# A change to a kernel

A Trainium2 kernel in raw Bass. Each change is traced through the code before it is run; then its result is given, and at the end why.

## The inputs

The reference program's inputs, by name, type and shape:

~~~text
L0_attn_x: float32 [4, 512, 128]
L0_attn_W_dq: float32 [64, 128]
L0_attn_W_uq: float32 [128, 64]
L0_attn_W_dkv: float32 [64, 128]
L0_attn_W_uk: float32 [128, 64]
L0_attn_W_uv: float32 [128, 64]
L0_attn_W_o: float32 [128, 128]
L0_ffn_router_w: float32 [128, 8]
L0_ffn_w0_kernel: float32 [8, 128, 688]
L0_ffn_w1_kernel: float32 [8, 128, 688]
L0_ffn_wo_kernel: float32 [8, 688, 128]
L1_attn_Wq: float32 [128, 128]
L1_attn_Wk: float32 [128, 128]
L1_attn_Wv: float32 [128, 128]
L1_attn_Wo: float32 [128, 128]
L1_attn_bo: float32 [128]
L1_ffn_Wr1: float32 [128, 32]
L1_ffn_br1: float32 [32]
L1_ffn_Wr2: float32 [32, 8]
L1_ffn_br2: float32 [8]
L1_ffn_Ws1: float32 [128, 512]
L1_ffn_bs1: float32 [512]
L1_ffn_Ws2: float32 [512, 128]
L1_ffn_bs2: float32 [128]
L1_ffn_We1: float32 [8, 128, 512]
L1_ffn_be1: float32 [8, 512]
L1_ffn_We2: float32 [8, 512, 128]
L1_ffn_be2: float32 [8, 128]
~~~

## The kernel

This version passes the check below. Parts that the changes do not touch are left out, as marked.

~~~python
from contextlib import ExitStack
import concourse.bass as bass
from concourse import mybir
F32 = mybir.dt.float32
F32R = mybir.dt.float32r
BF16 = mybir.dt.bfloat16
ALU = mybir.AluOpType
ACT = mybir.ActivationFunctionType
AX = mybir.AxisListType.X
P = 128
BATCH, SEQ, C = 4, 512, 128
TOK = BATCH * SEQ
TILES = TOK // P
QT = SEQ // P
BLOCKS = TOK // 512
EPS = 1e-5
G, E = 8, 8
GTOK = TOK // G
CAP = (int(2.0 * GTOK / E) + 3) // 4 * 4
HID0 = 688
HCH = -(-HID0 // P)
HP = 8 * -(-HID0 // (8 * HCH))
HSZ = [min(HP, HID0 - HP * c) for c in range(HCH)]
SLOTS = E * CAP
EP = SLOTS // P
HID1 = 512
ICH = HID1 // P
E1 = E + 1
RH = C // 4
NH = 16
HD = C // NH
KVL = 64
QUADS = NH // 4
UNITS = BATCH * QUADS
SCALE = float(HD) ** -0.5
NEG = -1e30
MROW = 3 * HD
MAX_ORDER = [(qt, r) for r in range(4) for qt in (QT - 1, 0, QT - 2, 1)]
VW = 32
CONST_PARTS = [("ident", P), ("iota", SLOTS), ("upper", P), ("mask_qk", P), ("mask_kq", P),
               ("sel", E * P), ("rev", E), ("slot0", E), ("q_lo", 1), ("k_lo", 1), ("k_one", 1)]
CONST_AT = {}
CONST_N = 0
for _name, _n in CONST_PARTS:
    CONST_AT[_name] = (CONST_N, CONST_N + _n)
    CONST_N += _n
def constants():
    import numpy as np
    t = np.zeros((P, CONST_N), np.float32)
    def part(name):
        a, b = CONST_AT[name]
        return t[:, a:b]
    row = np.arange(P)[:, None]
    col = np.arange(P)[None, :]
    part("ident")[:] = row == col
    part("iota")[:] = np.arange(SLOTS)
    part("upper")[:] = row < col
    part("mask_qk")[:] = np.where(col > row, NEG, 0.0)
    part("mask_kq")[:] = np.where(row > col, NEG, 0.0)
    for e in range(E):
        part("sel")[e, e * P:(e + 1) * P] = 1.0
    part("rev")[:] = E - np.arange(E)
    part("slot0")[:] = CAP * np.arange(E)
    lane = np.arange(P) % 32
    part("q_lo")[:, 0] = np.where(lane // HD == 1, -1.0, 0.0)
    part("k_lo")[:, 0] = np.where(lane // HD == 2, -1.0, np.where((lane == MROW) | (lane == MROW + 1), 1.0, 0.0))
    part("k_one")[:, 0] = np.where((lane == MROW) | (lane == MROW + 1), 1.0, 0.0)
    return t
class Chain:
    def __init__(self, eng, sem):
        self.eng, self.sem, self.n, self.i, self.per = eng, sem, 0, None, 0
    def step(self, ins):
        ins.then_inc(self.sem, 1)
        self.n += 1
        self.eng.wait_ge(self.sem, self.n if self.i is None else self.i * self.per + self.n)
    def loop(self, i, per):
        self.i, self.per, self.start = i, per, self.n
    def end(self, times):
        assert self.n - self.start == self.per, (self.n - self.start, self.per)
        self.n = self.start + times * self.per
        self.i = None
def program(nc, a, const, out):
    ctx = ExitStack()
    with ctx:
        def sb(name, shape, dt=F32):
            return ctx.enter_context(nc.sbuf_tensor(name, shape, dt))
        def sem(name):
            return ctx.enter_context(nc.semaphore(name))
        def sems(phase, names):
            return {n: sem(f"{phase}_{n}") for n in names.split()}
        K = sb("consts", [P, CONST_N])
        def const_part(name):
            lo, hi = CONST_AT[name]
            return K[:, lo:hi]
        IDENT, IOTA, SEL = const_part("ident"), const_part("iota"), const_part("sel")
        REV, SLOT0 = const_part("rev"), const_part("slot0")
        Q_LO, K_LO, K_ONE = const_part("q_lo"), const_part("k_lo"), const_part("k_one")
# ... lines 98 to 103 left out
        X = sb("X", [P, TILES, C])
        normed = sb("normed", [P, 2 * TOK])
        XN = normed[:, 0:TOK].rearrange("p (t c) -> p t c", t=TILES)
        XT = normed[:, TOK:2 * TOK]
# ... lines 108 to 111 left out
        def te(name, dt=F32):
            return sb(name, [P, TILES, E], dt)
        def tt(name):
            return sb(name, [P, TILES])
# ... lines 116 to 138 left out
        d1 = sb("d1", [P, E1, ICH, C])
        eo_f = eo[:, :, :, :].rearrange("p g e c -> p (g e c)")
        h1 = eo_f[0:RH + 1, 0:TOK]
        wpad = sb("wpad", [P, TILES, VW])
        wide_f = wide[:, :, :].rearrange("p t s -> p (t s)")
        def wide_part(k, n):
            return wide_f[:, 1024 * k:1024 * k + n]
        hs = wide_part(0, 2 * ICH * 512).rearrange("p (s c t) -> p s c t", s=2, c=ICH)
        wb = wide_part(4, 2 * 512).rearrange("p (s t) -> p s t", s=2)
        osb1 = wide_part(5, 512)
        wT = wide_part(6, TOK)[0:VW, :]
        awk, at = {}, 0
        for n, rows, cols in (("dq", KVL, C), ("uq", C, KVL), ("dkv", KVL, C), ("uk", C, KVL), ("uv", C, KVL),
                              ("o", C, C), ("q1", C, C), ("k1", C, C), ("v1", C, C), ("o1", C, C),
                              ("uqT", KVL, C), ("woT0", C, C), ("mqT", C, C), ("keffT", KVL, C), ("veff", KVL, C), ("be1_rows", E1 * ICH, P)):
            awk[n] = wide_f[0:rows, at:at + cols]
            at += cols
        uqT, woT0, mqT, keffT, veff, be1_rows = [awk[n] for n in "uqT woT0 mqT keffT veff be1_rows".split()]
        wq_rep = sb("wq_rep", [P, NH, 4, HD])
        wk_rep = sb("wk_rep", [P, NH, 4, HD])
        wv = sb("wv", [C, C])
        wqkv = sb("wqkv", [P, 3 * C])
        woT1 = sb("woT1", [C, C])
        bo_r = sb("bo_r", [1, C])
        qs = [sb(f"qs{n}", [P, SEQ], F32R) for n in range(4)]
        ks = [sb(f"ks{n}", [P, SEQ], F32R) for n in range(4)]
        qk_hi = sb("qk_hi", [P, 2, SEQ], F32R)
        mx = sb("mx", [P, 2, QT, 4])
        nm = sb("nm", [4, 2, SEQ], F32R)
        vtok = XN
        va = [eo_f[:, 512 * n:512 * n + 512].rearrange("p (t r v) -> p t r v", t=QT, r=4) for n in range(4)]
        pt = wide_part(0, 2 * 4 * SEQ).rearrange("p (s r q) -> p s r q", s=2, r=4)
        osb = wide_part(4, SEQ)
        prod = wide_part(0, NH * NH * HD)
        pvp = wide_part(2, 2 * NH * HD * NH).rearrange("p (s x) -> p s x", s=2)
        ei_f = ei[:, :, :, :].rearrange("p e g c -> p (e g c)")
        o_all = ei_f[:, 0:TOK].rearrange("p (t c) -> p t c", t=TILES)
        o_rows = ei_f[:, TOK:2 * TOK].rearrange("p (t c) -> p t c", t=TILES)
        qk_t = eo_f[:, 0:4 * 2 * C].rearrange("p (s c) -> p s c", s=4)
        vT_t = eo_f[:, 1024:1024 + 4 * C].rearrange("p (s d h) -> p s d h", s=4, d=HD)
        sc_t = eo_f[:, 1536:1536 + 4 * NH * NH].rearrange("p (s q k) -> p s q k", s=4, q=NH)
        pr_t = eo_f[:, 2560:2560 + 4 * NH * NH].rearrange("p (s q k) -> p s q k", s=4, q=NH)
        hmax, hsum, hrec = [sb(n, [P, 4, NH]) for n in ("hmax", "hsum", "hrec")]
        pvs = sb("pvs", [P, 2, NH, HD])
        heads_d = nc.dram_tensor("heads_d", (BATCH, NH, SEQ, HD), F32).ap()
        orec = sb("orec", [P, 16])
        otmp = sb("otmp", [P, 16, HD])
        pairs = [ctx.enter_context(nc.psum_tensor(f"banks{n}", [P, 2, 512], F32)) for n in range(4)]
        B = [pairs[n // 2][:, n % 2, :] for n in range(8)]
        x_in, const_in, aw_in, f0_in, f1_in, consts_up, zeros_up, x_out = [
            sem(n) for n in "x_in const_in aw_in f0_in f1_in consts_up zeros_up x_out".split()]
        vec_self, act_self, pool_self = sem("vec_self"), sem("act_self"), sem("pool_self")
        x_done = sem("x_done")
        prep_ps, prep_sb = sem("prep_ps"), sem("prep_sb")
        ln = sems("ln", "var std xn xt_ps xt")
        F0 = ("logits shifted ex m1 p1 m1c p2 gates disp disp_ps ei w_up0 w_up1 up gelu hid down eo cmb "
              "eot_ps eot ct_ps ct out out_free")
        F1 = "ones_row h1_ps h1 logits shifted ex dlt e2 wpad wt_ps wt wb_ps wb up silu hw down osb out out_free"
        AT = ("v_ps v va a_full a_hi a_free qk mx_ps mx nm_hi nm nm_dma st exp pv os heads")
        MX = "qkv_ps qkv sub ex pv_free pv o o_out rows ot_ps ot out_ps"
        PH = [sems("f0a", F0), sems("at0", AT), sems("f0b", F0),
              sems("f1a", F1), sems("at1", MX), sems("f1b", F1)]
# ... lines 201 to 203 left out
        def nm_dmas(eng, s, units):
            for u, j in units:
                eng.wait_ge(s["nm"], u + 1)
                for part in range(2):
                    eng.dma_start(qs[j][MROW + part:MROW + part + 97:32, :].bitcast(F32), nm[:, part, :].bitcast(F32))\
                       .then_inc(s["nm_dma"], 16)
# ... lines 210 to 216 left out
            def load_expert(s, n, e):
                e = bass.ds(e, 1)
                sp.dma_start(w0_s[n][:, :], a["L0_ffn_w0_kernel"][e, :, :].rearrange("e m h -> m (e h)"))\
                  .then_inc(s[f"w_up{n}"], 16)
                sp.dma_start(w1_s[n][:, :], a["L0_ffn_w1_kernel"][e, :, :].rearrange("e m h -> m (e h)"))\
                  .then_inc(s[f"w_up{n}"], 16)
                wo = a["L0_ffn_wo_kernel"][e, :, :].rearrange("e h m -> (e h) m")
                sp.dma_start(wo_s[n][0:HP, 0:HCH - 1, :], wo[0:HP * (HCH - 1), :].rearrange("(c p) m -> p c m", p=HP))\
                  .then_inc(s[f"w_up{n}"], 16)
                sp.dma_start(wo_s[n][0:HSZ[-1], HCH - 1, :], wo[HP * (HCH - 1):HID0, :]).then_inc(s[f"w_up{n}"], 16)
            def experts(s):
                for n in range(2):
                    load_expert(s, n, n)
                with sp.Fori(0, E // 2 - 1) as i:
                    for n in range(2):
                        sp.wait_ge(s["down"], 2 * i + n + 1)
                        load_expert(s, n, 2 * i + n + 2)
            def maxima(s):
                nm_dmas(sp, s, [(0, 0), (1, 1)])
                with sp.Fori(0, 3) as i:
                    nm_dmas(sp, s, [(4 * i + 2 + n, (2 + n) % 4) for n in range(4)])
                nm_dmas(sp, s, [(14, 2), (15, 3)])
            def mixing(s):
                with sp.Fori(0, BATCH) as i:
                    for n in range(4):
                        sp.wait_ge(s["o"], 4 * i + n + 1)
                        sp.dma_start(heads_d[bass.ds(i, 1), :, P * n:P * n + P, :].rearrange("b h p d -> p (b h) d"),
                                     o_all[:, bass.ds(4 * i + n, 1), :].rearrange("p t (h d) -> p (t h) d", h=NH))\
                          .then_inc(s["o_out"], 16)
                    sp.wait_ge(s["o_out"], 64 * i + 64)
                    rows = heads_d[bass.ds(i, 1), :, :, :].rearrange("b h s d -> (b h s d)")
                    sp.dma_start(o_rows[:, bass.ds(4 * i, 4), :], rows.rearrange("(t p c) -> p t c", p=P, c=C))\
                      .then_inc(s["rows"], 16)
# ... lines 250 to 260 left out
        def _(pool):
# ... lines 262 to 268 left out
            def combine_rows(s):
                pool.wait_ge(s["gates"], 1)
                for t in range(TILES):
                    for n, (sl, gate) in enumerate(((slot1, gate1), (slot2, gate2))):
                        ins = pool.tensor_scalar(cmb_tmp[:, n, :], IOTA, sl[:, t:t + 1], gate[:, t:t + 1],
                                                 ALU.is_equal, ALU.mult)
                    ch.step(ins)
                    ins = pool.tensor_tensor(wide[:, t, :], cmb_tmp[:, 0, :], cmb_tmp[:, 1, :], ALU.add)
                    ins.then_inc(s["cmb"], 1)
                    pool.wait_ge(s["cmb"], t + 1)
            def values(s):
                def fill(b, j):
                    pool.tensor_copy(va[j][:, :, :, 0:HD],
                                     vtok[:, bass.ds(4 * b, 4), 4 * HD * j:4 * HD * (j + 1)]
                                     .rearrange("p t (r d) -> p t r d", r=4)).then_inc(s["va"], 1)
                pool.wait_ge(s["v"], 4)
                for j in range(4):
                    ins = pool.memset(va[j][:, :, :, :], 0.0)
                ch.step(ins)
                for j in range(4):
                    pool.memset(va[j][:, :, :, HD:HD + 1], 1.0)
                for j in range(4):
                    fill(0, j)
# ... lines 292 to 295 left out
            def mixing(s):
                def weigh(u, j):
                    pool.wait_ge(s["ex"], u + 1)
                    p4 = pr_t[:, j, :, :].unsqueeze(2).to_broadcast([P, NH, HD, NH])
                    v4 = vT_t[:, j, :, :].unsqueeze(1).to_broadcast([P, NH, HD, NH])
                    pool.tensor_tensor(pvp[:, j % 2, :].rearrange("p (q d k) -> p q d k", q=NH, d=HD), p4, v4, ALU.mult)\
                        .then_inc(s["pv"], 1)
                weigh(0, 0)
                weigh(1, 1)
                with pool.Fori(0, 3) as i:
                    for n in range(4):
                        pool.wait_ge(s["pv_free"], 4 * i + n + 1)
                        weigh(4 * i + n + 2, (n + 2) % 4)
                for u in range(14, TILES):
                    pool.wait_ge(s["pv_free"], u - 1)
                    weigh(u, u % 4)
            def bias_row(s):
                pool.wait_ge(ln["xt"], BLOCKS * s["half"] + 1)
                pool.memset(h1[RH:RH + 1, :], 1.0).then_inc(s["ones_row"], 1)
# ... lines 315 to 321 left out
        def _(act):
            for n, name in (("dq", "L0_attn_W_dq"), ("uq", "L0_attn_W_uq"), ("dkv", "L0_attn_W_dkv"),
                            ("uk", "L0_attn_W_uk"), ("uv", "L0_attn_W_uv"), ("o", "L0_attn_W_o"),
                            ("q1", "L1_attn_Wq"), ("k1", "L1_attn_Wk"), ("v1", "L1_attn_Wv"), ("o1", "L1_attn_Wo")):
                act.dma_start(awk[n], a[name]).then_inc(aw_in, 16)
            act.dma_start(bo_r[:, :], a["L1_attn_bo"].rearrange("(o c) -> o c", o=1)).then_inc(aw_in, 16)
# ... lines 328 to 341 left out
            def norm(s):
                act.wait_ge(ln["var"], s["half"] + 1)
                act.activation(std[:, :], std[:, :], ACT.Sqrt).then_inc(ln["std"], 1)
                for q in range(4):
                    act.wait_ge(ln["xt_ps"], BLOCKS * s["half"] + q + 1)
                    act.activation(XT[:, 512 * q:512 * q + 512], B[q % 2], ACT.Copy).then_inc(ln["xt"], 1)
# ... lines 348 to 386 left out
                with act.Fori(0, BLOCKS) as i:
                    for e in range(E1):
                        if e < E:
                            act.wait_ge(s["wb_ps"], E * i + e + 1)
                            act.activation(wb[:, e % 2, :], B[4 + e % 2], ACT.Copy).then_inc(s["wb"], 1)
                        for c in range(ICH):
                            act.wait_ge(s["up"], E1 * ICH * i + ICH * e + c + 1)
                            act.activation(hs[:, e % 2, c, :], B[c], ACT.Silu, bias=be1c[:, e, c:c + 1])\
                               .then_inc(s["silu"], 1)
            def attention(s):
                norm(s)
                for q in range(4):
                    act.wait_ge(s["v_ps"], q + 1)
                    act.activation(vtok[:, 4 * q:4 * q + 4, :].rearrange("p t c -> p (t c)"), B[2 + q], ACT.Copy)\
                       .then_inc(s["v"], 1)
                def hi(n, k):
                    act.wait_ge(s["a_full"], n + 1)
                    act.activation(qk_hi[:, k, :], B[6], ACT.Identity, bias=(K_ONE if k else 0.0)).then_inc(s["a_hi"], 1)
                def max_hi(n, u, j):
                    act.wait_ge(s["a_full"], n + 1)
                    if not (isinstance(u, int) and u == 0):
                        act.wait_ge(s["nm_dma"], 32 * u)
                    act.activation(nm[:, 0, :], B[6][0:4, :], ACT.Identity, scale=-1.0).then_inc(s["nm_hi"], 1)
                def step(u, j, base, do):
                    n = base
                    for x in range(8):
                        kt, rp = x // 2, x % 2
                        q0 = P * kt
                        act.wait_ge(s["st"], 8 * u + x + 1)
                        act.activation(pt[:, kt % 2, 2 * rp:2 * rp + 2, q0:SEQ], pairs[1 + rp][:, :, q0:SEQ],
                                       ACT.Exp, scale=SCALE).then_inc(s["exp"], 1)
                        if x in (0, 4) and "a" in do:
                            hi(n, x // 4)
                            n += 1
                        if x == 2 and "o" in do:
                            act.wait_ge(s["pv"], u)
                            act.activation(osb, B[7], ACT.Copy).then_inc(s["os"], 1)
                        if x == 2 and "m" in do:
                            max_hi(n, u + 1, (j + 1) % 4)
                            n += 1
                for u in range(3):
                    hi(2 * u, 0)
                    hi(2 * u + 1, 1)
                max_hi(6, 0, 0)
                step(0, 0, 7, "am")
                with act.Fori(0, 3) as i:
                    for n in range(4):
                        step(4 * i + 1 + n, (1 + n) % 4, 10 + 16 * i + 4 * n, "amo")
                step(13, 1, 58, "mo")
                step(14, 2, 60, "mo")
                step(15, 3, 62, "o")
                act.wait_ge(s["pv"], UNITS)
                act.activation(osb, B[7], ACT.Copy).then_inc(s["os"], 1)
            def mixing(s):
                norm(s)
                def evacuate(u, j):
                    act.wait_ge(s["qkv_ps"], u + 1)
                    if not (isinstance(u, int) and u < 4):
                        act.wait_ge(s["pv"], u - 3)
                        act.wait_ge(s["sub"], u - 3)
                    act.activation(qk_t[:, j, :], B[2 + j % 2][:, 0:2 * C], ACT.Copy)
                    act.activation(vT_t[:, j, :, :].rearrange("p d h -> p h d"),
                                   B[2 + j % 2][:, 2 * C:3 * C].rearrange("p (h d) -> p h d", h=NH), ACT.Copy)\
                       .then_inc(s["qkv"], 1)
                def exponentials(u, j):
                    act.wait_ge(s["sub"], u + 1)
                    act.activation(pr_t[:, j, :, :], sc_t[:, j, :, :], ACT.Exp, scale=SCALE).then_inc(s["ex"], 1)
                for u in range(4):
                    evacuate(u, u)
                exponentials(0, 0)
                with act.Fori(0, 3) as i:
                    for n in range(4):
                        exponentials(4 * i + n + 1, (n + 1) % 4)
                        evacuate(4 * i + n + 4, n)
                for u in range(12, TILES - 1):
                    exponentials(u + 1, (u + 1) % 4)
                for q in range(4):
                    act.wait_ge(s["ot_ps"], q + 1)
                    act.activation(XT[:, 512 * q:512 * q + 512], B[q % 2], ACT.Copy).then_inc(s["ot"], 1)
# ... lines 466 to 472 left out
        def _(dve):
            ch = Chain(dve, vec_self)
            def bc(col, n=E):
                return col.unsqueeze(2).to_broadcast([P, TILES, n])
            def bce(row):
                return row.unsqueeze(1).to_broadcast([P, TILES, E])
# ... lines 479 to 486 left out
                def take(dst, rows, cols):
                    nonlocal k
                    dve.wait_ge(prep_ps, k + 1)
                    dve.tensor_copy(dst, B[k % 2][0:rows, 0:cols]).then_inc(prep_sb, 1)
                    k += 1
                def rep(dst):
                    nonlocal k
                    dve.wait_ge(prep_ps, k + 1)
                    for cp in range(3):
                        ins = dve.tensor_copy(dst[:, :, cp, :], B[k % 2][:, 0:C].rearrange("p (h d) -> p h d", h=NH))
                    ins.then_inc(prep_sb, 1)
                    k += 1
# ... lines 499 to 510 left out
            def norm(s):
                for t in range(TILES):
                    ins = dve.bn_stats(stats[:, t, :], X[:, t, :])
                ch.step(ins)
                for t in range(TILES):
                    ins = dve.bn_aggr(mv[:, t, :], stats[:, t, :])
                ch.step(ins)
                dve.tensor_scalar(std[:, :], mv[:, :, 1], EPS, None, ALU.add).then_inc(ln["var"], 1)
                dve.wait_ge(ln["std"], s["half"] + 1)
                ch.step(dve.reciprocal(rstd[:, :], std[:, :]))
                for t in range(TILES):
                    dve.tensor_scalar(XN[:, t, :], X[:, t, :], mv[:, t, 0:1], rstd[:, t:t + 1], ALU.subtract, ALU.mult)\
                       .then_inc(ln["xn"], 1)
            def softmax(s):
                dve.wait_ge(s["logits"], 1)
                lps = B[2][:, 0:TILES * E].rearrange("p (t e) -> p t e", e=E)
                ch.step(dve.tensor_reduce(top[:, :], lps, AX, ALU.max))
                dve.tensor_tensor(lg[:, :, :], lps, bc(top[:, :]), ALU.subtract).then_inc(s["shifted"], 1)
                dve.wait_ge(s["ex"], 1)
                ch.step(dve.tensor_reduce(sm[:, :], ex[:, :, :], AX, ALU.add))
                ch.step(dve.reciprocal(rs[:, :], sm[:, :]))
                ch.step(dve.tensor_tensor(raw[:, :, :], ex[:, :, :], bc(rs[:, :]), ALU.mult))
            def first_max(src, gate, one_hot):
                ch.step(dve.tensor_reduce(gate[:, :], src[:, :, :], AX, ALU.max))
                ch.step(dve.tensor_tensor(eq[:, :, :], src[:, :, :], bc(gate[:, :]), ALU.is_equal))
                ch.step(dve.tensor_tensor(key[:, :, :], eq[:, :, :], bce(REV), ALU.mult))
                ch.step(dve.tensor_reduce(km[:, :], key[:, :, :], AX, ALU.max))
                ch.step(dve.tensor_tensor(one_hot[:, :, :], key[:, :, :], bc(km[:, :]), ALU.is_equal))
            def slots(ps, one_hot, val, slot):
                ch.step(dve.tensor_scalar(eq[:, :, :], ps, float(CAP), None, ALU.is_lt))
                ch.step(dve.tensor_tensor(one_hot[:, :, :], one_hot[:, :, :], eq[:, :, :], ALU.mult))
                ch.step(dve.tensor_tensor(tmp8[:, :, :], ps, bce(SLOT0), ALU.add))
                ch.step(dve.tensor_tensor(tmp8[:, :, :], tmp8[:, :, :], one_hot[:, :, :], ALU.mult))
                ch.step(dve.tensor_reduce(slot[:, :], tmp8[:, :, :], AX, ALU.add))
                ch.step(dve.tensor_reduce(val[:, :], one_hot[:, :, :], AX, ALU.add))
                ch.step(dve.scalar_tensor_tensor(slot[:, :], slot[:, :], -1.0, val[:, :], ALU.add, ALU.add))
# ... lines 547 to 584 left out
            def add_half(s, q, ps):
                dve.wait_ge(s["out"], q + 1)
                xq = X[:, 4 * q:4 * q + 4, :].rearrange("p t c -> p (t c)")
                ins = dve.scalar_tensor_tensor(xq, ps, 0.5, xq, ALU.mult, ALU.add)
                ins.then_inc(s["out_free"], 1)
                dve.wait_ge(s["out_free"], q + 1)
            def mixture1(s, last):
# ... lines 592 to 604 left out
                with dve.Fori(0, BLOCKS) as i:
# ... lines 606 to 611 left out
                    dve.wait_ge(s["down"], i + 1)
                    dve.tensor_copy(osb1, B[6]).then_inc(s["osb"], 1)
                    dve.wait_ge(s["out"], i + 1)
                    xq = X[:, bass.ds(4 * i, 4), :].rearrange("p t c -> p (t c)")
# ... lines 616 to 619 left out
            def attention(s):
                norm(s)
                def split(n, u, j, k):
                    dve.wait_ge(s["a_full"], n + 1)
                    dve.wait_ge(s["a_hi"], 2 * u + k + 1)
                    dst, lo = ((qs, Q_LO), (ks, K_LO))[k]
                    dve.scalar_tensor_tensor(dst[j][:, :], qk_hi[:, k, :].bitcast(F32), lo, B[6], ALU.mult, ALU.add)\
                       .then_inc(s["a_free"], 1)
                def max_lo(n, u, j):
                    dve.wait_ge(s["nm_hi"], u + 1)
                    dve.scalar_tensor_tensor(nm[:, 1, :], B[6][0:4, :], -1.0, nm[:, 0, :].bitcast(F32),
                                             ALU.mult, ALU.subtract).then_inc(s["nm"], 1)
                    dve.wait_ge(s["nm"], u + 1)
                    dve.sem_inc(s["a_free"], 1)
                def maxima(u, j, x):
                    qt, r = MAX_ORDER[x]
                    dve.wait_ge(s["mx_ps"], 16 * u + x + 1)
                    hi_k = P * (qt + 1)
                    dve.tensor_reduce(mx[:, j % 2, qt, r:r + 1], B[x % 2][:, 0:hi_k], AX, ALU.max).then_inc(s["mx"], 1)
                def heads_out(n, u, b, j):
# ... lines 640 to 650 left out
                    dve.wait_ge(s["heads"], u + 1)
                def step(u, b, j, base, do):
                    n = base
                    for x in range(8):
                        if "b" in do:
                            maxima(u + 2, (j + 2) % 4, 2 * x)
                            maxima(u + 2, (j + 2) % 4, 2 * x + 1)
                        if x == 1 and "a" in do:
                            split(n, u + 3, (j + 3) % 4, 0)
                            n += 1
                        if x == 3 and "m" in do:
                            max_lo(n, u + 1, (j + 1) % 4)
                            n += 1
                        if x == 5 and "a" in do:
                            split(n, u + 3, (j + 3) % 4, 1)
                            n += 1
                        if x == 6 and "o" in do:
                            heads_out(n, u - 1, b if j else b - 1, (j + 3) % 4)
                            n += 1
# ... lines 670 to 686 left out
                step(15, 3, 3, 62, "o")
                heads_out(63, UNITS - 1, 3, 3)
            def mixing(s):
                norm(s)
                def scores(u, j):
                    dve.wait_ge(s["qkv"], u + 1)
                    q4 = qk_t[:, j, 0:C].rearrange("p (q d) -> p q d", q=NH).unsqueeze(2).to_broadcast([P, NH, NH, HD])
                    k4 = qk_t[:, j, C:2 * C].rearrange("p (k d) -> p k d", k=NH).unsqueeze(1).to_broadcast([P, NH, NH, HD])
                    p4 = prod.rearrange("p (q k d) -> p q k d", q=NH, k=NH)
                    ch.step(dve.tensor_tensor(p4, q4, k4, ALU.mult))
                    ch.step(dve.tensor_reduce(sc_t[:, j, :, :], p4, AX, ALU.add))
                    ch.step(dve.tensor_reduce(hmax[:, j, :], sc_t[:, j, :, :], AX, ALU.max))
                    m3 = hmax[:, j, :].unsqueeze(2).to_broadcast([P, NH, NH])
                    dve.tensor_tensor(sc_t[:, j, :, :], sc_t[:, j, :, :], m3, ALU.subtract).then_inc(s["sub"], 1)
                def sums(u, j):
                    dve.wait_ge(s["ex"], u + 1)
                    ch.step(dve.tensor_reduce(hsum[:, j, :], pr_t[:, j, :, :], AX, ALU.add))
                    ch.step(dve.reciprocal(hrec[:, j, :], hsum[:, j, :]))
                def outputs(u, j):
                    dve.wait_ge(s["pv"], u + 1)
                    p4 = pvp[:, j % 2, :].rearrange("p (q d k) -> p q d k", q=NH, d=HD)
                    dve.tensor_reduce(pvs[:, j % 2, :, :], p4, AX, ALU.add).then_inc(s["pv_free"], 1)
                    dve.wait_ge(s["pv_free"], u + 1)
                    r3 = hrec[:, j, :].unsqueeze(2).to_broadcast([P, NH, HD])
                    dve.tensor_tensor(o_all[:, bass.ds(u, 1), :].rearrange("p t (q d) -> p (t q) d", q=NH),
                                      pvs[:, j % 2, :, :], r3, ALU.mult).then_inc(s["o"], 1)
                scores(0, 0)
                scores(1, 1)
                sums(0, 0)
                with dve.Fori(0, 3) as i:
                    ch.loop(i, 20)
                    for n in range(4):
                        scores(4 * i + n + 2, (n + 2) % 4)
                        sums(4 * i + n + 1, (n + 1) % 4)
                        outputs(4 * i + n, n)
                    ch.end(3)
                for u in range(12, TILES):
                    if u + 2 < TILES:
                        scores(u + 2, (u + 2) % 4)
                    if u + 1 < TILES:
                        sums(u + 1, (u + 1) % 4)
                    outputs(u, u % 4)
                for q in range(4):
                    dve.wait_ge(s["out_ps"], q + 1)
                    xq = X[:, 4 * q:4 * q + 4, :].rearrange("p t c -> p (t c)")
                    ch.step(dve.tensor_tensor(xq, B[2 + q], xq, ALU.add))
# ... lines 733 to 738 left out
            mixing(PH[4])
            mixture1(PH[5], True)
        @block.tensor
        def _(pe):
# ... lines 743 to 746 left out
            def prep():
                k = 0
                def give(need, rows, cols, lhsT=None, rhs=None, tr=None):
                    nonlocal k
                    pe.wait_ge(prep_sb, need)
                    o = B[k % 2][0:rows, 0:cols]
                    if tr is not None:
                        ins = pe.transpose(o, tr, IDENT[0:tr.shape[0], 0:tr.shape[0]])
                    else:
                        ins = pe.matmul(o, lhsT, rhs, start=True, stop=True)
                    ins.then_inc(prep_ps, 1)
                    k += 1
# ... lines 759 to 766 left out
                give(6, C, C, lhsT=w["dkv"], rhs=veff)
                give(7, C, C, tr=w["q1"])
                give(8, C, C, tr=w["k1"])
                give(9, C, C, tr=w["v1"])
# ... lines 771 to 773 left out
            def norm(s):
                for t in range(TILES):
                    pe.wait_ge(ln["xn"], TILES * s["half"] + t + 1)
                    if t % 4 == 0 and t >= 8:
                        pe.wait_ge(ln["xt"], BLOCKS * s["half"] + t // 4 - 1)
                    ins = pe.transpose(B[(t // 4) % 2][:, P * (t % 4):P * (t % 4) + P], XN[:, t, :], IDENT)
                    if t % 4 == 3:
                        ins.then_inc(ln["xt_ps"], 1)
            def xt_tile(t):
                return XT[:, P * t:P * t + P]
            def mixture0(s):
                norm(s)
                pe.wait_ge(f0_in, 16)
                for t in range(TILES):
                    pe.wait_ge(ln["xt"], BLOCKS * s["half"] + t // 4 + 1)
                    ins = pe.matmul(B[2][:, E * t:E * t + E], xt_tile(t), rw[:, :], start=True, stop=True)
                ins.then_inc(s["logits"], 1)
                def par(m, k):
                    return m.rearrange("p (g k) e -> p g k e", k=2)[:, :, k, :]
                pe.wait_ge(s["m1"], 1)
                ps = B[3][:, 0:TILES * E].rearrange("p (t e) -> p t e", e=E)
                pe.matmul(ps, upper_b[:, :], m1_b[:, :, :], start=True, stop=False, skip_group_check=True)
                pe.matmul(par(ps, 1), ones_b[:, :], par(m1_b[:, :, :], 0), start=False, stop=True,
                          skip_group_check=True).then_inc(s["p1"], 1)
                pe.wait_ge(s["m1c"], 1)
                ps = B[4][:, 0:TILES * E].rearrange("p (t e) -> p t e", e=E)
                pe.matmul(ps, upper_b[:, :], m2_b[:, :, :], start=True, stop=False, skip_group_check=True)
                pe.matmul(par(ps, 1), ones_b[:, :], par(m2_b[:, :, :], 0), start=False, stop=False, skip_group_check=True)
                for k in range(2):
                    for j in range(2):
                        ins = pe.matmul(par(ps, k), ones_b[:, :], par(m1c_b[:, :, :], j), start=False,
                                        stop=(k == 1 and j == 1), skip_group_check=True)
                ins.then_inc(s["p2"], 1)
                for g in range(G):
# ... lines 808 to 815 left out
                with pe.Fori(0, E // 2) as i:
                    for n in range(2):
                        pe.wait_ge(s[f"w_up{n}"], 64 * i + 64)
                        xin = ei[:, bass.ds(2 * i + n, 1), :, :].rearrange("p e g c -> p (e g c)")
                        def down(c):
                            if c == 0:
                                pe.wait_ge(s["eo"], 2 * i + n + 1)
                            pe.wait_ge(s["hid"], 2 * HCH * i + HCH * n + c + 3)
                            ins = pe.matmul(B[4], wo_s[n][0:HSZ[c], c, :], hid[0:HSZ[c], c, :],
                                            start=(c == 0), stop=(c == HCH - 1))
                            if c == HCH - 1:
                                ins.then_inc(s["down"], 1)
                        for c in range(HCH):
                            m = HSZ[c]
                            hc = slice(HP * c, HP * c + m)
                            pe.wait_ge(s["hid"], 2 * HCH * i + HCH * n + c + 1)
                            pe.matmul(B[c % 2][0:m, :], w0_s[n][:, hc], xin, start=True, stop=True)
                            pe.matmul(B[2 + c % 2][0:m, :], w1_s[n][:, hc], xin, start=True, stop=True)\
                              .then_inc(s["up"], 1)
                            if c >= 2:
# ... lines 836 to 846 left out
                def turn(t):
                    pe.wait_ge(s["cmb"], t + 1)
                    if t >= 2:
                        pe.wait_ge(s["ct"], t - 1)
                    for ep in range(EP):
                        ins = pe.transpose(B[2 + t % 2][:, P * ep:P * ep + P], wide[:, t, P * ep:P * ep + P], IDENT)
                    ins.then_inc(s["ct_ps"], 1)
                turn(0)
                for t in range(TILES):
                    pe.wait_ge(s["ct"], t + 1)
                    if t % 4 == 0 and t >= 8:
                        pe.wait_ge(s["out_free"], t // 4 - 1)
                    for ep in range(EP):
# ... lines 860 to 867 left out
            def mixture1(s):
                norm(s)
                pe.wait_ge(f1_in, 16 * (E + 9))
                for q in range(BLOCKS):
                    pe.wait_ge(ln["xt"], BLOCKS * s["half"] + q + 1)
                    if q >= 2:
                        pe.wait_ge(s["h1"], q - 1)
                    pe.matmul(B[2 + q % 2][0:RH, :], wr1[:, :], XT[:, 512 * q:512 * q + 512], start=True, stop=True)\
                      .then_inc(s["h1_ps"], 1)
                pe.wait_ge(s["ones_row"], 1)
                pe.wait_ge(s["h1"], BLOCKS)
                for t in range(TILES):
                    ins = pe.matmul(B[2][:, E * t:E * t + E], h1[:, P * t:P * t + P], wr2[:, :], start=True, stop=True)
                ins.then_inc(s["logits"], 1)
                pe.wait_ge(s["wpad"], 1)
                for t in range(TILES):
                    if t % 4 == 0 and t >= 8:
                        pe.wait_ge(s["wt"], t // 4 - 1)
                    ins = pe.transpose(B[(t // 4) % 2][0:VW, P * (t % 4):P * (t % 4) + P], wpad[:, t, :], IDENT)
# ... lines 887 to 889 left out
                with pe.Fori(0, BLOCKS) as i:
                    xin = XT[:, bass.ds(512 * i, 512)]
                    wrow = wT[:, bass.ds(512 * i, 512)]
                    pe.matmul(B[6], be2r[0:E1, :], wT[0:E1, bass.ds(512 * i, 512)], start=True, stop=False)
                    def up(e):
                        if e < E:
                            pe.matmul(B[4 + e % 2], SEL[0:VW, P * e:P * e + P], wrow, start=True, stop=True)\
                              .then_inc(s["wb_ps"], 1)
                        for c in range(ICH):
                            if e >= 1:
                                pe.wait_ge(s["silu"], E1 * ICH * i + ICH * (e - 1) + c + 1)
                            pe.matmul(B[c], u1[:, e, P * c:P * c + P], xin, start=True, stop=True)\
                              .then_inc(s["up"], 1)
                    def down(e):
                        for c in range(ICH):
                            if e < E:
                                pe.wait_ge(s["hw"], E * ICH * i + ICH * e + c + 1)
                            else:
                                pe.wait_ge(s["silu"], E1 * ICH * i + ICH * e + c + 1)
                            ins = pe.matmul(B[6], d1[:, e, c, :], hs[:, e % 2, c, :], start=False,
                                            stop=(e == E and c == ICH - 1))
                        if e == E:
                            ins.then_inc(s["down"], 1)
# ... lines 913 to 916 left out
                    down(E)
                    pe.wait_ge(s["osb"], i + 1)
                    for k in range(4):
                        ins = pe.transpose(B[7][:, P * k:P * k + P], osb1[:, P * k:P * k + P], IDENT)
                    ins.then_inc(s["out"], 1)
            def attention(s):
                norm(s)
                for t in range(TILES):
                    pe.wait_ge(ln["xt"], BLOCKS * s["half"] + t // 4 + 1)
                    ins = pe.matmul(B[2 + t // 4][:, P * (t % 4):P * (t % 4) + P], xt_tile(t), wv[:, :],
                                    start=True, stop=True)
                    if t % 4 == 3:
                        ins.then_inc(s["v_ps"], 1)
                pe.wait_ge(s["v"], 4)
                def project(n, b, j, k):
                    if not (isinstance(n, int) and n == 0):
                        pe.wait_ge(s["a_free"], n)
                    w = (wq_rep, wk_rep)[k][:, 4 * j:4 * j + 4, :, :].rearrange("p r s d -> p (r s d)")
                    pe.matmul(B[6], w, XT[:, bass.ds(SEQ * b, SEQ)], start=True, stop=True).then_inc(s["a_full"], 1)
                def max_rows(n, u, j):
                    pe.wait_ge(s["a_free"], n)
                    pe.wait_ge(s["mx"], 16 * u + 17)
                    for qt in range(QT):
                        ins = pe.transpose(B[6][0:4, P * qt:P * qt + P], mx[:, j % 2, qt, :], IDENT)
                    ins.then_inc(s["a_full"], 1)
                def heads_turn(n, u):
                    pe.wait_ge(s["a_free"], n)
                    pe.wait_ge(s["os"], u + 1)
                    for qt in range(QT):
                        ins = pe.transpose(B[6][:, P * qt:P * qt + P], osb[:, P * qt:P * qt + P], IDENT)
                    ins.then_inc(s["a_full"], 1)
                def rows(u, j, x):
                    qt, r = MAX_ORDER[x]
                    hi_k = P * (qt + 1)
                    h = slice(32 * r, 32 * r + 32)
                    pe.wait_ge(s["mx"], 16 * u + x)
                    pe.matmul(B[x % 2][:, P * qt:P * qt + P], ident_b[:, :], mask_qk_b[:, :],
                              start=True, stop=False, skip_group_check=True)
                    pe.matmul(B[x % 2][:, 0:hi_k], qs[j][h, P * qt:P * qt + P], ks[j][h, 0:hi_k],
                              start=False, stop=True, skip_group_check=True).then_inc(s["mx_ps"], 1)
                def scores(u, j, x):
                    kt, rp = x // 2, x % 2
                    q0 = P * kt
                    if not (isinstance(u, int) and u == 0 and x < 2):
                        pe.wait_ge(s["exp"], 8 * u + x - 1)
                    for k in range(2):
                        r = 2 * rp + k
                        h = slice(32 * r, 32 * r + 32)
                        pe.matmul(pairs[1 + rp][:, k, q0:q0 + P], ident_b[:, :], mask_kq_b[:, :],
                                  start=True, stop=False, skip_group_check=True)
                        ins = pe.matmul(pairs[1 + rp][:, k, q0:SEQ], ks[j][h, P * kt:P * kt + P], qs[j][h, q0:SEQ],
                                        start=False, stop=True, skip_group_check=True)
                    ins.then_inc(s["st"], 1)
                def weigh(u, j, kt):
                    q0 = P * kt
                    if kt == 0:
                        pe.wait_ge(s["va"], u + 1)
                        if not (isinstance(u, int) and u == 0):
                            pe.wait_ge(s["os"], u)
                    pe.wait_ge(s["exp"], 8 * u + 2 * kt + 2)
                    for r in range(4):
                        ins = pe.matmul(B[7][32 * r:32 * r + 32, q0:SEQ], va[j][:, kt, r, :], pt[:, kt % 2, r, q0:SEQ],
                                        start=(kt == 0), stop=(kt == QT - 1), skip_group_check=True)
                    if kt == QT - 1:
                        ins.then_inc(s["pv"], 1)
                def step(u, b, j, base, do):
                    n = base
                    pe.wait_ge(s["a_free"], base)
                    pe.wait_ge(s["nm_dma"], 32 * (u + 1))
                    for x in range(8):
                        if "b" in do:
                            rows(u + 2, (j + 2) % 4, 2 * x)
                        scores(u, j, x)
                        if x == 0 and "a" in do:
                            project(n, b + 1 if j else b, (j + 3) % 4, 0)
                            n += 1
                        if x == 2 and "m" in do:
                            max_rows(n, u + 1, (j + 1) % 4)
                            n += 1
                        if x == 4 and "a" in do:
                            project(n, b + 1 if j else b, (j + 3) % 4, 1)
                            n += 1
                        if x == 6 and "o" in do:
                            heads_turn(n, u - 1)
                            n += 1
                        if "b" in do:
                            rows(u + 2, (j + 2) % 4, 2 * x + 1)
                        if x == 1 and "o" in do:
                            weigh(u - 1, (j + 3) % 4, QT - 1)
                        if x % 2 and x > 1:
                            weigh(u, j, x // 2 - 1)
                for u in range(3):
                    project(2 * u, 0, u, 0)
                    project(2 * u + 1, 0, u, 1)
                pe.wait_ge(s["a_free"], 6)
                for x in range(16):
                    rows(0, 0, x)
                max_rows(6, 0, 0)
                for x in range(16):
                    rows(1, 1, x)
                step(0, 0, 0, 7, "abm")
                with pe.Fori(0, 3) as i:
                    for n in range(4):
                        step(4 * i + 1 + n, i + (1 + n) // 4, (1 + n) % 4, 10 + 16 * i + 4 * n, "abmo")
                step(13, 3, 1, 58, "bmo")
                step(14, 3, 2, 60, "mo")
                step(15, 3, 3, 62, "o")
                weigh(UNITS - 1, 3, QT - 1)
                heads_turn(63, UNITS - 1)
            def mixing(s):
                norm(s)
                for t in range(TILES):
                    pe.wait_ge(ln["xt"], BLOCKS * s["half"] + t // 4 + 1)
                    if t >= 2:
                        pe.wait_ge(s["qkv"], t - 1)
                    pe.matmul(B[2 + t % 2][:, 0:3 * C], xt_tile(t), wqkv[:, :], start=True, stop=True)\
                      .then_inc(s["qkv_ps"], 1)
                pe.wait_ge(s["qkv"], TILES)
                for b in range(BATCH):
                    if b >= 2:
                        pe.wait_ge(s["ot"], b - 1)
                    pe.wait_ge(s["rows"], 16 * b + 16)
                    for k in range(4):
                        ins = pe.transpose(B[b % 2][:, P * k:P * k + P], o_rows[:, 4 * b + k, :], IDENT)
                    ins.then_inc(s["ot_ps"], 1)
                for t in range(TILES):
                    pe.wait_ge(s["ot"], t // 4 + 1)
                    o = B[2 + t // 4][:, P * (t % 4):P * (t % 4) + P]
                    pe.matmul(o, xt_tile(t), woT1[:, :], start=True, stop=False)
                    ins = pe.matmul(o, ones[:, :], bo_r[:, :], start=False, stop=True)
                    if t % 4 == 3:
                        ins.then_inc(s["out_ps"], 1)
            prep()
            mixture0(PH[0])
            attention(PH[1])
            mixture0(PH[2])
            mixture1(PH[3])
            mixing(PH[4])
            mixture1(PH[5])
INPUTS = ["L0_attn_x", "L0_attn_W_dq", "L0_attn_W_uq", "L0_attn_W_dkv", "L0_attn_W_uk", "L0_attn_W_uv", "L0_attn_W_o",
# ... lines 1057 to 1060 left out
def kernel(**inputs):
# ... lines 1062 to 1066 left out
    for name in INPUTS:
        v = np.ascontiguousarray(inputs[name])
        arrays["in_" + name] = v
        args[name] = nc.dram_tensor("in_" + name, v.shape, F32, kind="ExternalInput").ap()
    arrays["in_const"] = constants()
    const = nc.dram_tensor("in_const", (P, CONST_N), F32, kind="ExternalInput").ap()
    out = nc.dram_tensor("out_x", (BATCH, SEQ, C), F32, kind="ExternalOutput").ap()
# ... lines 1074 to 1077 left out
~~~

## The check

Each version is built for the chip and then run in the instruction-level simulator with its race detector on. The run must end, and the outputs must be finite and agree with the reference within bounds. A version can fail by a data race, a semaphore race, a deadlock, NaN or inf, wrong values, a read of memory that it has not written, or a refusal by the build. The simulator fills memory that was never written with NaN and refuses most reads of bytes that still belong to an earlier tile.

## Change 1, to the kernel above

~~~diff
--- before.py
+++ after.py
@@ -35,6 +35,8 @@
 SCALE = float(HD) ** -0.5
 NEG = -1e30
 MROW = 3 * HD
+WEIGH = [(kt, q, q + (SEQ - P * kt) // 2) for kt in range(QT) for q in (P * kt, P * kt + (SEQ - P * kt) // 2)][:5]
+WEIGH_LAST = [(QT - 2, SEQ - P, SEQ), (QT - 1, SEQ - P, SEQ)]
 MAX_ORDER = [(qt, r) for r in range(4) for qt in (QT - 1, 0, QT - 2, 1)]
 VW = 32
 CONST_PARTS = [("ident", P), ("iota", SLOTS), ("upper", P), ("mask_qk", P), ("mask_kq", P),
@@ -167,8 +169,8 @@
         nm = sb("nm", [4, 2, SEQ], F32R)
         vtok = XN
         va = [eo_f[:, 512 * n:512 * n + 512].rearrange("p (t r v) -> p t r v", t=QT, r=4) for n in range(4)]
-        pt = wide_part(0, 2 * 4 * SEQ).rearrange("p (s r q) -> p s r q", s=2, r=4)
-        osb = wide_part(4, SEQ)
+        pt = wide_part(0, QT * 4 * SEQ).rearrange("p (s r q) -> p s r q", s=QT, r=4)
+        osb = eo_f[:, 4 * 512:5 * 512]
         prod = wide_part(0, NH * NH * HD)
         pvp = wide_part(2, 2 * NH * HD * NH).rearrange("p (s x) -> p s x", s=2)
         ei_f = ei[:, :, :, :].rearrange("p e g c -> p (e g c)")
@@ -413,12 +415,12 @@
                         kt, rp = x // 2, x % 2
                         q0 = P * kt
                         act.wait_ge(s["st"], 8 * u + x + 1)
-                        act.activation(pt[:, kt % 2, 2 * rp:2 * rp + 2, q0:SEQ], pairs[1 + rp][:, :, q0:SEQ],
+                        act.activation(pt[:, kt, 2 * rp:2 * rp + 2, q0:SEQ], pairs[1 + rp][:, :, q0:SEQ],
                                        ACT.Exp, scale=SCALE).then_inc(s["exp"], 1)
                         if x in (0, 4) and "a" in do:
                             hi(n, x // 4)
                             n += 1
-                        if x == 2 and "o" in do:
+                        if x == 1 and "o" in do:
                             act.wait_ge(s["pv"], u)
                             act.activation(osb, B[7], ACT.Copy).then_inc(s["os"], 1)
                         if x == 2 and "m" in do:
@@ -967,15 +969,14 @@
                         ins = pe.matmul(pairs[1 + rp][:, k, q0:SEQ], ks[j][h, P * kt:P * kt + P], qs[j][h, q0:SEQ],
                                         start=False, stop=True, skip_group_check=True)
                     ins.then_inc(s["st"], 1)
-                def weigh(u, j, kt):
-                    q0 = P * kt
-                    if kt == 0:
+                def weigh(u, j, kt, q0, q1):
+                    if kt == 0 and q0 == 0:
                         pe.wait_ge(s["va"], u + 1)
                         if not (isinstance(u, int) and u == 0):
                             pe.wait_ge(s["os"], u)
                     pe.wait_ge(s["exp"], 8 * u + 2 * kt + 2)
                     for r in range(4):
-                        ins = pe.matmul(B[7][32 * r:32 * r + 32, q0:SEQ], va[j][:, kt, r, :], pt[:, kt % 2, r, q0:SEQ],
+                        ins = pe.matmul(B[7][32 * r:32 * r + 32, q0:q1], va[j][:, kt, r, :], pt[:, kt, r, q0:q1],
                                         start=(kt == 0), stop=(kt == QT - 1), skip_group_check=True)
                     if kt == QT - 1:
                         ins.then_inc(s["pv"], 1)
@@ -1001,10 +1002,10 @@
                             n += 1
                         if "b" in do:
                             rows(u + 2, (j + 2) % 4, 2 * x + 1)
-                        if x == 1 and "o" in do:
-                            weigh(u - 1, (j + 3) % 4, QT - 1)
-                        if x % 2 and x > 1:
-                            weigh(u, j, x // 2 - 1)
+                        if x < 2 and "o" in do:
+                            weigh(u - 1, (j + 3) % 4, *WEIGH_LAST[x])
+                        if x > 2:
+                            weigh(u, j, *WEIGH[x - 3])
                 for u in range(3):
                     project(2 * u, 0, u, 0)
                     project(2 * u + 1, 0, u, 1)
@@ -1021,7 +1022,8 @@
                 step(13, 3, 1, 58, "bmo")
                 step(14, 3, 2, 60, "mo")
                 step(15, 3, 3, 62, "o")
-                weigh(UNITS - 1, 3, QT - 1)
+                for x in range(2):
+                    weigh(UNITS - 1, 3, *WEIGH_LAST[x])
                 heads_turn(63, UNITS - 1)
             def mixing(s):
                 norm(s)
~~~

### Trace

1. The diff, hunk by hunk.
   - `WEIGH`, `WEIGH_LAST`: new module tables of (kt, q0, q1) column chunks.
   - `pt` grows from 2 to `QT` slots in `wide`; `osb` moves from `wide_part(4, SEQ)` to `eo_f[:, 2048:2560]`.
   - ACT `step`: the exponentials write slot `kt`; the `osb` copy moves from x == 2 to x == 1 (semaphores pv, os).
   - PE `weigh`: takes q0, q1; the va/os waits apply only for kt == 0 and q0 == 0; it writes B[7] in column chunks, `start=(kt == 0)` unchanged.
   - PE `step` and its tail: chunks are issued at x = 0, 1 for the previous unit and at x = 3..7 for this one.

2. Tables by hand. kt=0 has half 256: (0,0,256), (0,256,512). kt=1 has half 192: (1,128,320), (1,320,512). kt=2 has half 128: (2,256,384), (2,384,512). `[:5]` keeps five entries, ending in (2,256,384). `WEIGH_LAST` is (2,384,512), (3,384,512). Every causal column of each kt is covered once. Index x-3 runs 0..4 for x = 3..7. Coverage is sound.

3. Space and bounds. CAP = (64+3)//4*4 = 64 and SLOTS = 512, so `wide` has 16*512 = 8192 columns. `pt` needs 4*4*512 = 8192: it fits exactly. `osb` ends at 2560 in `eo_f`, and `pr_t` already reaches 3584. The `va` views end at 2048, so `osb` does not touch them. No allocation grows.

4. Does the larger `pt` meet older users of `wide`? The rows of `cmb` are read in `turn` by PE transposes earlier in PE order than attention, and every exponential waits on `st` from a later matmul. The Trainium skill states that MATMULs start and complete in program order, which covers those reads. Afterwards, `combine_rows` waits `gates`, which follows DVE's attention and norm. `osb` in `eo` is first written after pv = 1, behind the mixture's PE reads, and is last read by `heads_turn(63)`, whose result DVE consumes before the next norm. The lines of mixture0 that write `eo` are partly left out; the printed order shows no clash.

5. Is a `pt` slot overwritten while still read? For unit u, slot 0 is written after st = 8u+1. Its readers for u-1 stood at x = 3, 4 of step u-1. Slot 1 was read at x = 5, 6. Slot 2 is read at x = 7 and again at x = 0 of step u, while its write waits st = 8u+5, a later matmul. Slot 3 is read at x = 1 of step u and rewritten after st = 8u+7. All closed by PE order and the `st` waits.

6. Is each chunk read after its exponentials? For u = 5, x = 3 and 4 wait exp 42 (kt 0), x = 5 and 6 wait exp 44, x = 7 waits exp 46. At step 6, x = 0 again waits 46, and x = 1 waits 48. The exponentials write columns q0:SEQ, so each chunk lies inside written bytes.

7. Can the moved waits deadlock? In step u, ACT at x = 1 raises exp to 8u+2 and then waits pv >= u. PE reaches `WEIGH_LAST[1]` at x = 1 after `scores(u,1)`, needing exp 8u-1 and 8u, both from step u-1 or earlier. The `rows` calls before it need mx 16(u+2)+2 and +3, which DVE's `maxima` at x = 0 and 1 supply before `split`. PE then raises pv, ACT raises os to u, and `weigh(u, ..., 0, 0, 256)` at x = 3 passes. PE's `scores(u,3)` needs only exp 8u+2, already given. The last unit: the tail issues both last chunks, pv = 16, ACT copies, os = 16, and `heads_turn(63)` proceeds. No cycle.

8. Is B[7] shared by ACT and PE at once? ACT's copy waits pv >= u, raised only by the kt = 3 chunk, once per unit. The next PE write of B[7] is (0,0,256), which waits os >= u; the unguarded chunk (0,256,512) follows it on the same queue. Unit 0 has no previous copy. Closed.

9. Does splitting kt = 0 keep the accumulation? The call is `pe.matmul(B[7][32 * r:32 * r + 32, q0:q1], ..., start=(kt == 0), ...)`. Each r fills one 32-partition quadrant of one bank. The Trainium skill's PSUM page states that a first matmul clears the written bits, not the data, over the whole 2 KiB bank on the quadrants written, whichever columns it writes.
   Run for quadrant r:
   - (0,0,256), start: bits 0..255 set, data is the kt 0 product.
   - (0,256,512), start again: all bits of the bank in this quadrant cleared, then 256..511 set. Columns 0..255 keep data with bits clear.
   - (1,128,320), no start: columns 128..255 find bits clear and overwrite; columns 256..319 add.
   - (1,320,512): adds. (2,256,384), (2,384,512), (3,384,512): add.
   So columns 128..255 lose the product with keys 0..127.

10. Could the clear be confined to the written columns, so that nothing is lost? The printed `scores` relies on the opposite: it starts on `q0:q0 + P` with the mask and then writes `q0:SEQ` with `start=False`, needing columns beyond q0+P to overwrite the earlier data there. `rows` does the same. Since that version passes, the whole-bank clear is what runs. `skip_group_check=True` is set on the call, so the group check is skipped.

11. Effect. For queries 128..255 of every unit and head, numerator and the ones column of `va` both cover keys 128..255 only. The diagonal key is present, so the sum is positive and the result finite. It is a softmax over about a quarter to under two thirds fewer keys than causal attention needs, and it enters X, hence all later layers. Queries 0..127 are right, as nothing later touches them; 256..511 are right.

12. Weighing. Slots, waits, bounds and collisions close. Step 9 is certain on every schedule and raises no error by itself. The forecast is finite but wrong values for a quarter of the tokens in the first attention.

Verdict before the run: it gives wrong values (chance of passing: 3 in 100).

### Result

The version produced NaN or inf.

~~~text
NonfiniteError: orec has 8 nonfinite elements, 0.048828125%
~~~

## Trying a fix

Step 9 found this fault. The 8 nonfinite elements are likely one `orec` value broadcast over `HD`: 8 of 128*16*8 is 0.048828125%. Step 11's positive sum can underflow to 0, since the maximum still counts the lost keys. Exactly one start per unit and quadrant is needed.

~~~diff
--- before.py
+++ after.py
@@ -978,5 +978,5 @@
                     for r in range(4):
                         ins = pe.matmul(B[7][32 * r:32 * r + 32, q0:q1], va[j][:, kt, r, :], pt[:, kt, r, q0:q1],
-                                        start=(kt == 0), stop=(kt == QT - 1), skip_group_check=True)
+                                        start=(kt == 0 and q0 == 0), stop=(kt == QT - 1), skip_group_check=True)
                     if kt == QT - 1:
                         ins.then_inc(s["pv"], 1)
~~~

Chunk (0, 0, 256) clears the whole bank's bits in its quadrant. Chunk (0, 256, 512), now without start, finds clear bits and overwrites the previous unit's data. Chunk (1, 128, 320) then adds onto set bits everywhere, so queries 128..255 regain keys 0..127. No count, wait or space changes. The remaining risk is a second fault in the larger `pt` or the moved `osb`, involving left-out lines; the recounted waits make that small. Chance of passing: 93 in 100.

The patched version passed the check.

The run confirms that one start per unit and quadrant removes the nonfinite values; the patched version was not run on a chip. The patch cures the fault and gives up nothing: chunks, four `pt` slots and the early `osb` copy stay. The message does not show which element of `orec` was nonfinite, nor whether it was NaN or infinite. That `orec` is broadcast over `HD` is a guess at left-out lines of `heads_out`, marked "likely" in the try, and the underflow to 0 is inferred too.

## Why change 1 failed

The rule that decides comes from the Trainium skill's PSUM page: a starting matmul clears the written bits, not the data, of the whole 2 KiB bank on its quadrant. Before the change, kt = 0 was one chunk over all 512 columns, so each quadrant had one start per unit. By the same page a chip would also lose the product, without an error (not run); whether a nonfinite value follows depends on the data.

The trace in hindsight. Step 9 found the cause. Step 11 chose the wrong symptom: "The diagonal key is present, so the sum is positive and the result finite." A positive exponential was assumed not to underflow. The printed `maxima` reduces `B[x % 2][:, 0:hi_k]`, so the maximum includes keys 0..127, and `ACT.Exp` runs on scores shifted by it. With those keys dropped, nothing guarantees a term equal to 1: query 128 keeps only its diagonal key. That possibility was visible; whether the inputs reach it was not.

Step 11 also miscounts "about a quarter to under two thirds fewer keys". A query q in 128..255 needs q + 1 keys and keeps q − 127, so it loses 128 of 129 down to 128 of 256, half or more. Step 12 repeats "finite". The orderings that steps 5 and 8 rely on hold, and the patched version leaves them as they were.

To carry over. When an accumulating matmul is split by columns inside one bank and quadrant, check that no chunk starts while an earlier chunk there still has products to add. When softmax terms are then lost, check whether the subtracted maximum still belongs to the summed keys before calling the result finite.
